# A change to a kernel

A Trainium2 kernel in raw Bass. Each change is traced through the code before it is run; then its result is given, and at the end why.

## The inputs

From the reference program:

~~~python
kernel_name = 'mk_conv_seq_d1_conv_nchw256_r4_248427'
_drawn_inputs = setup_inputs
def setup_inputs(seed: int=0):
    np.random.seed(seed)
    _w = jnp.asarray
    def _rec_inputs():
        import jax
        import jax.numpy as jnp
        _gk = jax.random.key(seed)
        x = 7.22e-05 + 1 * jax.random.normal(jax.random.fold_in(_gk, 1), (8, 64, 16, 16), jnp.float32)
        return x
    x = _rec_inputs()
    def _L0_conv_setup():
        import jax, jax.numpy as jnp
        import numpy as np
        EPS = 1e-05
        GROUPS = 32
        def group_norm(x, w, b):
            B, C, H, W = x.shape
            g = GROUPS
            xr = x.reshape(B, g, C // g, H * W)
            mean = xr.mean(axis=(2, 3), keepdims=True)
            var = xr.var(axis=(2, 3), keepdims=True)
            h = ((xr - mean) / jnp.sqrt(var + EPS)).reshape(B, C, H, W)
            return h * w[None, :, None, None] + b[None, :, None, None]
        key = jax.random.key(seed)
        ks = jax.random.split(key, 7)
        B, C, H, W = (8, 64, 16, 16)
        d = C // 8
        x = jax.random.normal(ks[0], (B, C, H, W), dtype=jnp.float32)
        norm_w = 1.0 + 0.1 * jax.random.normal(ks[1], (C,), dtype=jnp.float32)
        norm_b = 0.1 * jax.random.normal(ks[2], (C,), dtype=jnp.float32)
        s = 1.0 / np.sqrt(C)
        Wq = jax.random.normal(ks[3], (d, C), dtype=jnp.float32) * s
        Wk = jax.random.normal(ks[4], (d, C), dtype=jnp.float32) * s
        Wv = jax.random.normal(ks[5], (C, C), dtype=jnp.float32) * s
        Wproj = jax.random.normal(ks[6], (C, C), dtype=jnp.float32) * s
        gamma = jnp.full((1,), 0.5, dtype=jnp.float32)
        return {'x': x, 'norm_w': norm_w, 'norm_b': norm_b, 'Wq': Wq, 'Wk': Wk, 'Wv': Wv, 'Wproj': Wproj, 'gamma': gamma}
    _L0_conv_all = _L0_conv_setup()
    _L0_conv_in = {k: v for k, v in _L0_conv_all.items() if k in ('norm_w', 'norm_b', 'Wq', 'Wk', 'Wv', 'Wproj', 'gamma')}
    del _L0_conv_all
    return {'x': x, 'L0_conv_norm_w': _L0_conv_in['norm_w'], 'L0_conv_norm_b': _L0_conv_in['norm_b'], 'L0_conv_Wq': _L0_conv_in['Wq'], 'L0_conv_Wk': _L0_conv_in['Wk'], 'L0_conv_Wv': _L0_conv_in['Wv'], 'L0_conv_Wproj': _L0_conv_in['Wproj'], 'L0_conv_gamma': _L0_conv_in['gamma']}
def setup_inputs(seed=0):
    import zlib
    import numpy as np
    out = dict(_drawn_inputs(seed))
    spreads = {}
    factors = {'L0_conv_norm_w': 2.878}
    for name, (base, spread) in spreads.items():
        noise = np.random.default_rng([zlib.crc32(name.encode()), seed]).standard_normal(out[name].shape)
        drawn = base * np.exp(spread * noise) if base else spread * noise
        out[name] = jnp.asarray(drawn.astype(out[name].dtype))
    for name, factor in factors.items():
        out[name] = (out[name] * factor).astype(out[name].dtype)
    return out
~~~

## The kernel

This version passes the check below.

~~~python
from contextlib import ExitStack
import concourse.bass as bass
from concourse import mybir
ALU = mybir.AluOpType
ACT = mybir.ActivationFunctionType
AX_X = mybir.AxisListType.X
F32 = mybir.dt.float32
F32R = mybir.dt.float32r
BF16 = mybir.dt.bfloat16
B, C, HH, WW = 8, 64, 16, 16
N = HH * WW
GROUPS = 32
CPG = C // GROUPS
D = C // 8
EPS = 1e-5
SCALE = float(D) ** -0.5
P = 128
PAIRS = B // 2
QUADS = B // 4
UW = 2 * C
PARTS = 4
ROWS = PARTS * D
NH = N // P
NORM_W, NORM_B, GAMMA, QMASK, KMASK = range(5)
WQ = KMASK + 1
WK = WQ + 2 * ROWS
WV = WK + 2 * ROWS
WPROJ = WV + P
PACK_COLS = WPROJ + P
WARM = (3968, 640, 1536, 512, 1024)
def build_attention(nc, x, pack, out):
    x_pairs = x.rearrange("(j s) c n -> j (s c) n", s=2)
    out_pairs = out.rearrange("(j s) c n -> j (s c) n", s=2)
    with ExitStack() as ctx:
        def sb(name, shape, dt=F32):
            return ctx.enter_context(nc.sbuf_tensor(name, shape, dt))
        def bank(name):
            return ctx.enter_context(nc.psum_tensor(name, [P, 512], F32))
        def sem(name):
            return ctx.enter_context(nc.semaphore(name))
        X = sb("X", [P, PAIRS, N])
        par = sb("par", [P, PACK_COLS])
        zeros = sb("zeros", [P, 512], BF16)
        neg_half_g = sb("neg_half_g", [P, P])
        ident = sb("ident", [P, P])
        ident_r = sb("ident_r", [P, P], F32R)
        neg_ones = sb("neg_ones", [P, P], F32R)
        exponent = sb("exponent", [P, 2])
        warm_exp = sb("warm_exp", [P, 1])
        stats = sb("stats", [P, PAIRS, 6])
        mv = sb("mv", [P, PAIRS, 2])
        dev = sb("dev", [P, PAIRS])
        dev2 = sb("dev2", [P, PAIRS])
        var = sb("var", [P, PAIRS])
        negm_w = sb("negm_w", [P, PAIRS])
        rstd = sb("rstd", [P, PAIRS])
        mul = sb("mul", [P, PAIRS])
        add = sb("add", [P, PAIRS])
        H = sb("H", [P, PAIRS, N])
        WU = sb("WU", [P, P])
        QKhi = sb("QKhi", [P, QUADS, 2 * N], F32R)
        Qs = sb("Qs", [P, QUADS, N], F32R)
        Ks = sb("Ks", [P, QUADS, N], F32R)
        U = sb("U", [P, PAIRS, NH, 2, UW])
        mx = sb("mx", [P, PAIRS, 2, NH])
        MXC = sb("MXC", [P, PAIRS, NH, P], F32R)
        MXT = sb("MXT", [P, PAIRS, N], F32R)
        E = sb("E", [P, B, NH, N])
        rec = sb("rec", [P, PAIRS * NH, 2])
        Z = sb("Z", [P, PAIRS, NH, 2, C])
        Y = sb("Y", [P, PAIRS, N])
        bank_q, bank_k = bank("bank_q"), bank("bank_k")
        bank_m = bank("bank_m")
        bank_u = bank("bank_u")
        bank_st = [bank("st0"), bank("st1")]
        bank_s = [bank("s0"), bank("s1")]
        bank_gn = bank_st
        last = PAIRS - 1
        bank_pv = {(p, h): (bank_q, bank_u)[p % 2] if (p, h) != (last, 1) else bank_s[0] for p in range(PAIRS) for h in range(NH)}
        bank_t = {(p, h): bank_k if (p, h) != (last, 1) else bank_s[1] for p in range(PAIRS) for h in range(NH)}
        x_in = [sem(f"x_in{j}") for j in range(PAIRS)]
        par_in = sem("par_in")
        zeros_set, mxc_zeroed, neg_g_set, ident_set = sem("zeros_set"), sem("mxc_zeroed"), sem("neg_g_set"), sem("ident_set")
        exponent_set, identr_set = sem("exponent_set"), sem("identr_set")
        ones_set, pool_chain = sem("ones_set"), sem("pool_chain")
        stats_done, mv_done, group_stats = sem("stats_done"), sem("mv_done"), sem("group_stats")
        dev_done, dev2_done, var_done, negm_w_done = sem("dev_done"), sem("dev2_done"), sem("var_done"), sem("negm_w_done")
        rstd_done, mul_done, add_done = sem("rstd_done"), sem("mul_done"), sem("add_done")
        h_dve, h_act = sem("h_dve"), sem("h_act")
        wu_ready, wu_kept = sem("wu_ready"), sem("wu_kept")
        qk_ready, qk_high, qk_stacked = sem("qk_ready"), sem("qk_high"), sem("qk_stacked")
        u_ready, u_kept = sem("u_ready"), sem("u_kept")
        s_ready, max_done, max_high, max_cols = sem("s_ready"), sem("max_done"), sem("max_high"), sem("max_cols")
        max_turned, max_rows = sem("max_turned"), sem("max_rows")
        st_ready, exp_done = sem("st_ready"), sem("exp_done")
        pv_ready, rec_done, z_done, turned = sem("pv_ready"), sem("rec_done"), sem("z_done"), sem("turned")
        y_done, y_out = sem("y_done"), sem("y_out")
        block = ctx.enter_context(nc.Block())
        @block.sync
        def _(sp):
            for j in (0, 2):
                sp.dma_start(X[:, j, :], x_pairs[j]).then_inc(x_in[j], 16)
            for j in range(last):
                sp.wait_ge(y_done, NH * (j + 1))
                sp.dma_start(out_pairs[j], Y[:, j, :]).then_inc(y_out, 16)
            for h in range(NH):
                tokens = slice(h * P, (h + 1) * P)
                sp.wait_ge(y_done, NH * last + h + 1)
                sp.dma_start(out_pairs[last][:, tokens], Y[:, last, tokens]).then_inc(y_out, 16)
            sp.wait_ge(y_out, 16 * (last + NH))
        @block.gpsimd
        def _(pool):
            nc.gpsimd.memset(ident[:], 0.0).then_inc(pool_chain, 1)
            nc.gpsimd.memset(neg_half_g[:], -1.0 / CPG).then_inc(pool_chain, 1)
            pool.wait_ge(pool_chain, 1)
            nc.gpsimd.affine_select(out=ident[:], in_=ident[:], compare_op=ALU.not_equal, fill=1.0, base=0,
                                    pattern=[[-1, P]], channel_multiplier=1).then_inc(ident_set, 1)
            blocks = neg_half_g[:].rearrange("p (g c) -> p g c", c=CPG)
            pool.wait_ge(pool_chain, 2)
            nc.gpsimd.affine_select(out=blocks, in_=blocks, compare_op=ALU.is_ge, fill=0.0, base=0,
                                    pattern=[[-CPG, P // CPG], [0, CPG]], channel_multiplier=1).then_inc(pool_chain, 1)
            pool.wait_ge(pool_chain, 3)
            nc.gpsimd.affine_select(out=blocks, in_=blocks, compare_op=ALU.is_ge, fill=0.0, base=CPG - 1,
                                    pattern=[[CPG, P // CPG], [0, CPG]], channel_multiplier=-1).then_inc(neg_g_set, 1)
            nc.gpsimd.memset(exponent[:], -0.5).then_inc(exponent_set, 1)
            nc.gpsimd.memset(neg_ones[:].bitcast(F32), -1.0).then_inc(ones_set, 1)
            nc.gpsimd.memset(MXC[:].rearrange("p j h c -> p (j h c)").bitcast(F32), 0.0).then_inc(mxc_zeroed, 1)
            nc.gpsimd.memset(U[:].rearrange("p j h s c -> p (j h s) c")[:, :, C:UW], 1.0).then_inc(ones_set, 1)
            pool.wait_ge(exponent_set, 1)
            for q in range(QUADS):
                two = slice(2 * q, 2 * q + 2)
                pool.wait_ge(var_done, q + 1)
                nc.gpsimd.tensor_tensor(rstd[:, two], var[:, two], exponent[:], ALU.pow).then_inc(rstd_done, 1)
        @block.scalar
        def _(act):
            for j in (1, 3):
                act.dma_start(X[:, j, :], x_pairs[j]).then_inc(x_in[j], 16)
            act.dma_start(par[:], pack).then_inc(par_in, 16)
            act.wait_ge(zeros_set, 1)
            nc.scalar.activation(warm_exp[:], zeros[:, 0:1], ACT.Exp)
            def keep_high(q):
                for t, src in enumerate((bank_q, bank_k)):
                    act.wait_ge(qk_ready, 2 * q + t + 1)
                    nc.scalar.copy(QKhi[:, q, t * N:(t + 1) * N], src[:, 0:N]).then_inc(qk_high, 1)
            def norm_odd(q):
                j = 2 * q + 1
                act.wait_ge(mul_done, q + 1)
                act.wait_ge(add_done, 2 * q + 1)
                act.wait_ge(x_in[j], 16)
                nc.scalar.activation(H[:, j, :], X[:, j, :], ACT.Identity, bias=add[:, j:j + 1],
                                     scale=mul[:, j:j + 1]).then_inc(h_act, 1)
            def keep_u(q):
                act.wait_ge(u_ready, q + 1)
                nc.scalar.copy(U[:, 2 * q:2 * q + 2, :, :, 0:C].rearrange("p j h s c -> p (j h s) c"),
                               bank_u[:].rearrange("p (g c) -> p g c", c=C)).then_inc(u_kept, 1)
            def keep_max_rows(p):
                act.wait_ge(max_turned, p + 1)
                half = (p % 2) * N
                nc.scalar.copy(MXT[:, p, :], bank_m[:, half:half + N]).then_inc(max_rows, 1)
            def exps(b):
                act.wait_ge(st_ready, b + 1)
                nc.scalar.activation(E[:, b, :, :].rearrange("p h n -> p (h n)"), bank_st[b % 2][:], ACT.Exp,
                                     scale=SCALE).then_inc(exp_done, 1)
            def keep_wu():
                act.wait_ge(wu_ready, 1)
                nc.scalar.activation(WU[:], bank_m[:, 0:P], ACT.Copy,
                                     scale=par[:, GAMMA:GAMMA + 1]).then_inc(wu_kept, 1)
            act.wait_ge(ident_set, 1)
            nc.scalar.copy(ident_r[:], ident[:]).then_inc(identr_set, 1)
            norm_odd(0)
            keep_wu()
            norm_odd(1)
            keep_high(0)
            keep_u(0)
            keep_high(1)
            keep_u(1)
            for p in range(PAIRS):
                keep_max_rows(p)
                exps(2 * p)
                exps(2 * p + 1)
        @block.vector
        def _(dve):
            nc.vector.memset(zeros[:], 0.0).then_inc(zeros_set, 1)
            def channel_stats(q):
                for j in (2 * q, 2 * q + 1):
                    dve.wait_ge(x_in[j], 16)
                    nc.vector.bn_stats(stats[:, j, :], X[:, j, :]).then_inc(stats_done, 1)
                for j in (2 * q, 2 * q + 1):
                    dve.wait_ge(stats_done, j + 1)
                    nc.vector.bn_aggr(mv[:, j, :], stats[:, j, :]).then_inc(mv_done, 1)
            def group_var(q):
                two = slice(2 * q, 2 * q + 2)
                dve.wait_ge(group_stats, q + 1)
                neg = bank_gn[q][:, 0:4].rearrange("p (j t) -> p t j", t=2)
                nc.vector.tensor_tensor(dev[:, two], neg[:, 0, :], mv[:, two, 0], ALU.add).then_inc(dev_done, 1)
                dve.wait_ge(dev_done, q + 1)
                nc.vector.tensor_tensor(dev2[:, two], dev[:, two], dev[:, two], ALU.mult).then_inc(dev2_done, 1)
                dve.wait_ge(dev2_done, q + 1)
                nc.vector.scalar_tensor_tensor(out=var[:, two], in0=dev2[:, two], scalar=EPS, in1=neg[:, 1, :],
                                               op0=ALU.add, op1=ALU.subtract).then_inc(var_done, 1)
                if q == 0:
                    dve.wait_ge(par_in, 16)
                nc.vector.tensor_scalar(negm_w[:, two], neg[:, 0, :], par[:, NORM_W:NORM_W + 1], None,
                                        ALU.mult).then_inc(negm_w_done, 1)
            def affine(q):
                j = 2 * q
                dve.wait_ge(rstd_done, q + 1)
                nc.vector.tensor_scalar(mul[:, j:j + 2], rstd[:, j:j + 2], par[:, NORM_W:NORM_W + 1], None,
                                        ALU.mult).then_inc(mul_done, 1)
                dve.wait_ge(negm_w_done, q + 1)
                for i in (1, 0):
                    nc.vector.tensor_scalar(add[:, j + i:j + i + 1], negm_w[:, j + i:j + i + 1],
                                            rstd[:, j + i:j + i + 1], par[:, NORM_B:NORM_B + 1], ALU.mult,
                                            ALU.add).then_inc(add_done, 1)
                dve.wait_ge(mul_done, q + 1)
                dve.wait_ge(add_done, 2 * q + 2)
                nc.vector.tensor_scalar(H[:, j, :], X[:, j, :], mul[:, j:j + 1], add[:, j:j + 1], ALU.mult,
                                        ALU.add).then_inc(h_dve, 1)
            def stack(q):
                for t, (dst, src, mask) in enumerate(((Qs, bank_q, QMASK), (Ks, bank_k, KMASK))):
                    dve.wait_ge(qk_high, 2 * q + t + 1)
                    nc.vector.scalar_tensor_tensor(out=dst[:, q, :], in0=QKhi[:, q, t * N:(t + 1) * N].bitcast(F32),
                                                   scalar=par[:, mask:mask + 1], in1=src[:, 0:N],
                                                   op0=ALU.mult, op1=ALU.add).then_inc(qk_stacked, 1)
            def row_max(b):
                dve.wait_ge(s_ready, b + 1)
                nc.vector.tensor_reduce(mx[:, b // 2, b % 2, :], bank_s[b % 2][:].rearrange("p (h m) -> p h m", h=NH),
                                        AX_X, ALU.max).then_inc(max_done, 1)
            def split_max(p):
                r = 2 * ROWS * (p % 2)
                high = MXC[:, p, :, r:r + ROWS + 1:ROWS].rearrange("p h s -> p s h")
                low = MXC[:, p, :, r + 1:r + ROWS + 2:ROWS].rearrange("p h s -> p s h")
                if p == 0:
                    dve.wait_ge(mxc_zeroed, 1)
                dve.wait_ge(max_done, 2 * p + 2)
                nc.vector.tensor_copy(high, mx[:, p, :, :]).then_inc(max_high, 1)
                dve.wait_ge(max_high, p + 1)
                nc.vector.tensor_tensor(low, mx[:, p, :, :], high.bitcast(F32), ALU.subtract).then_inc(max_cols, 1)
            def normalize(p, h):
                k = NH * p + h
                dve.wait_ge(pv_ready, k + 1)
                pv = bank_pv[p, h][:, h * 2 * P:(h + 1) * 2 * P].rearrange("p (s c) -> p s c", c=P)
                nc.vector.reciprocal(rec[:, k, :].unsqueeze(2), pv[:, :, C:C + 1]).then_inc(rec_done, 1)
                dve.wait_ge(rec_done, k + 1)
                nc.vector.tensor_tensor(Z[:, p, h, :, :], pv[:, :, 0:C],
                                        rec[:, k, :].unsqueeze(2).to_broadcast([P, 2, C]), ALU.mult).then_inc(z_done, 1)
            def residual(p, h):
                dve.wait_ge(turned, NH * p + h + 1)
                tokens = slice(h * P, (h + 1) * P)
                nc.vector.tensor_tensor(Y[:, p, tokens], bank_t[p, h][:, tokens], X[:, p, tokens],
                                        ALU.add).then_inc(y_done, 1)
            channel_stats(0)
            channel_stats(1)
            group_var(0)
            group_var(1)
            affine(0)
            affine(1)
            stack(0)
            for p in range(PAIRS):
                row_max(2 * p)
                row_max(2 * p + 1)
                split_max(p)
                if p == 1:
                    stack(1)
                if p >= 2:
                    for h in range(NH):
                        normalize(p - 2, h)
                    for h in range(NH):
                        residual(p - 2, h)
            for p in range(PAIRS - 2, PAIRS):
                for h in range(NH):
                    normalize(p, h)
                for h in range(NH):
                    residual(p, h)
        @block.tensor
        def _(pe):
            pe.wait_ge(zeros_set, 1)
            def keep_warm(stage, bank):
                left = WARM[stage]
                while left > 0:
                    n = min(left, 512)
                    nc.tensor.matmul(bank[:, 0:n], zeros[:, 0:P], zeros[:, 0:n], start=True, stop=True)
                    left -= n
            def weights_u():
                pe.wait_ge(par_in, 16)
                nc.tensor.matmul(bank_m[:, 0:P], par[:, WV:WV + P], par[:, WPROJ:WPROJ + P], start=True,
                                 stop=True).then_inc(wu_ready, 1)
            def group_stats_of(q):
                if q == 0:
                    pe.wait_ge(neg_g_set, 1)
                pe.wait_ge(mv_done, 2 * q + 2)
                nc.tensor.matmul(bank_gn[q][:, 0:4], neg_half_g[:],
                                 mv[:, 2 * q:2 * q + 2, :].rearrange("p j t -> p (j t)"), start=True,
                                 stop=True).then_inc(group_stats, 1)
            def project_qk(q):
                if q == 0:
                    pe.wait_ge(par_in, 16)
                pe.wait_ge(h_dve, q + 1)
                pe.wait_ge(h_act, q + 1)
                if q >= 1:
                    pe.wait_ge(qk_stacked, 2 * q)
                for dst, w in ((bank_q, WQ), (bank_k, WK)):
                    for i, j in enumerate((2 * q, 2 * q + 1)):
                        mm = nc.tensor.matmul(dst[2 * ROWS * i:2 * ROWS * (i + 1), 0:N], par[:, w:w + 2 * ROWS],
                                              H[:, j, :], start=True, stop=True)
                    mm.then_inc(qk_ready, 1)
            def project_u(q):
                if q == 0:
                    pe.wait_ge(wu_kept, 1)
                else:
                    pe.wait_ge(u_kept, q)
                for i, j in enumerate((2 * q, 2 * q + 1)):
                    for h in range(NH):
                        k = (i * NH + h) * P
                        mm = nc.tensor.matmul(bank_u[:, k:k + P], H[:, j, h * P:(h + 1) * P], WU[:], start=True,
                                              stop=True)
                mm.then_inc(u_ready, 1)
            def scores_by_query(p):
                if p % 2 == 0:
                    pe.wait_ge(qk_stacked, p + 2)
                if p >= 1:
                    pe.wait_ge(max_done, 2 * p)
                for h in range(NH):
                    for b in (2 * p, 2 * p + 1):
                        r = ROWS * (b % 4)
                        mm = nc.tensor.matmul(bank_s[b % 2][:, h * N:(h + 1) * N],
                                              Qs[r:r + ROWS, b // 4, h * P:(h + 1) * P], Ks[r:r + ROWS, b // 4, :],
                                              start=True, stop=True)
                        if h == NH - 1:
                            mm.then_inc(s_ready, 1)
            def turn_max(p):
                if p == 0:
                    pe.wait_ge(identr_set, 1)
                else:
                    pe.wait_ge(max_rows, p)
                pe.wait_ge(max_cols, p + 1)
                half = (p % 2) * N
                for h in range(NH):
                    mm = nc.tensor.matmul(bank_m[:, half + h * P:half + (h + 1) * P], MXC[:, p, h, :], ident_r[:],
                                          start=True, stop=True)
                mm.then_inc(max_turned, 1)
            def scores_by_key(p):
                if p >= 1:
                    pe.wait_ge(exp_done, 2 * p)
                for h in range(NH):
                    for b in (2 * p, 2 * p + 1):
                        r = ROWS * (b % 4)
                        nc.tensor.matmul(bank_st[b % 2][:, h * N:(h + 1) * N], Ks[r:r + ROWS, b // 4, h * P:(h + 1) * P],
                                         Qs[r:r + ROWS, b // 4, :], start=(h == 0), stop=False, skip_group_check=True)
                if p == 0:
                    pe.wait_ge(ones_set, 1)
                pe.wait_ge(max_rows, p + 1)
                for h in range(NH):
                    for b in (2 * p, 2 * p + 1):
                        r = ROWS * (b % 4)
                        mm = nc.tensor.matmul(bank_st[b % 2][:, h * N:(h + 1) * N], neg_ones[r:r + 2, :],
                                              MXT[r:r + 2, p, :], start=False, stop=(h == NH - 1),
                                              skip_group_check=True)
                        if h == NH - 1:
                            mm.then_inc(st_ready, 1)
            def weigh_values(p, h):
                if h == 0:
                    if p == 0:
                        pe.wait_ge(ones_set, 2)
                        pe.wait_ge(qk_stacked, 2 * QUADS)
                    if p % 2 == 0:
                        pe.wait_ge(u_kept, p // 2 + 1)
                    if p >= 2:
                        pe.wait_ge(z_done, NH * (p - 1))
                for s in range(2):
                    b = 2 * p + s
                    if h == 0:
                        pe.wait_ge(exp_done, b + 1)
                    k = (2 * h + s) * P
                    for m in range(NH):
                        mm = nc.tensor.matmul(bank_pv[p, h][:, k:k + UW], E[:, b, m, h * P:(h + 1) * P],
                                              U[:, p, m, s, :], start=(m == 0), stop=(m == NH - 1))
                if p == last:
                    mm.then_inc(pv_ready, 1)
                elif h == NH - 1:
                    mm.then_inc(pv_ready, NH)
            def turn_output(p, h):
                pe.wait_ge(z_done, NH * p + h + 1)
                if p >= 1 and h == 0:
                    pe.wait_ge(y_done, NH * p)
                mm = nc.tensor.transpose(bank_t[p, h][:, h * P:(h + 1) * P],
                                         Z[:, p, h, :, :].rearrange("p s c -> p (s c)"), ident[:])
                if p == last:
                    mm.then_inc(turned, 1)
                elif h == NH - 1:
                    mm.then_inc(turned, NH)
            keep_warm(0, bank_s[0])
            group_stats_of(0)
            keep_warm(1, bank_s[0])
            group_stats_of(1)
            keep_warm(2, bank_s[0])
            weights_u()
            project_qk(0)
            project_u(0)
            keep_warm(3, bank_s[0])
            scores_by_query(0)
            project_qk(1)
            project_u(1)
            scores_by_query(1)
            turn_max(0)
            scores_by_key(0)
            keep_warm(4, bank_m)
            turn_max(1)
            for p in range(last):
                weigh_values(p, 0)
                if p + 2 < PAIRS:
                    scores_by_query(p + 2)
                scores_by_key(p + 1)
                weigh_values(p, 1)
                if p >= 1:
                    for h in range(NH):
                        turn_output(p - 1, h)
                if p + 2 < PAIRS:
                    turn_max(p + 2)
            weigh_values(last, 0)
            for h in range(NH):
                turn_output(last - 1, h)
            weigh_values(last, 1)
            for h in range(NH):
                turn_output(last, h)
def pack_parameters(norm_w, norm_b, Wq, Wk, Wv, Wproj, gamma, np):
    pack = np.zeros((P, PACK_COLS), np.float32)
    part = (np.arange(P) % ROWS) // D
    pack[:, QMASK] = np.where(part >= 2, -1.0, 0.0)
    pack[:, KMASK] = np.where(part % 2 == 1, -1.0, 0.0)
    for s in range(2):
        rows = slice(s * C, (s + 1) * C)
        pack[rows, NORM_W], pack[rows, NORM_B] = norm_w, norm_b
        for part in range(PARTS):
            k = s * ROWS + part * D
            pack[rows, WQ + k:WQ + k + D] = Wq.T
            pack[rows, WK + k:WK + k + D] = Wk.T
        pack[rows, WV + s * C:WV + (s + 1) * C] = Wv
        pack[rows, WPROJ + s * C:WPROJ + (s + 1) * C] = Wproj.T
    pack[:, GAMMA] = gamma[0]
    return pack
def kernel(x, L0_conv_norm_w, L0_conv_norm_b, L0_conv_Wq, L0_conv_Wk, L0_conv_Wv, L0_conv_Wproj, L0_conv_gamma):
    import numpy as np
    import concourse.bacc as bacc
    from concourse.bass_utils import run_bass_kernel_spmd
    x = np.ascontiguousarray(x).reshape(B, C, N)
    pack = pack_parameters(*(np.asarray(v) for v in (L0_conv_norm_w, L0_conv_norm_b, L0_conv_Wq, L0_conv_Wk,
                                                      L0_conv_Wv, L0_conv_Wproj, L0_conv_gamma)), np)
    nc = bacc.Bacc("TRN2", target_bir_lowering=False, num_devices=1)
    arrays = {"x_dram": x, "pack_dram": pack}
    args = [nc.dram_tensor(name, v.shape, F32, kind="ExternalInput").ap() for name, v in arrays.items()]
    out = nc.dram_tensor("out_dram", (B, C, N), F32, kind="ExternalOutput").ap()
    build_attention(nc, *args, out)
    got = run_bass_kernel_spmd(nc, [arrays], core_ids=[0])
    return got.results[0]["out_dram"].reshape(B, C, HH, WW)
~~~

## The check

Each version is built for the chip and then run in the instruction-level simulator with its race detector on. The run must end, and the outputs must be finite and agree with the reference within bounds. A version can fail by a data race, a semaphore race, a deadlock, NaN or inf, wrong values, a read of memory that it has not written, or a refusal by the build. The simulator fills memory that was never written with NaN and refuses most reads of bytes that still belong to an earlier tile. The race detector takes semaphore waits and drains, with what follows from them, as order. Queue order serves between TensorE's matmuls and transposes, except in the row-tile case below; on another engine it does not order a compute instruction's write after an earlier compute instruction's read, whatever the distance. It also counts as data races, when nothing orders them, two engines on one PSUM bank and 32-partition quadrant, reads included; two matmuls from different row tiles of one tiling mode into one bank and quadrant; and two Pool instructions in which different Q7 cores both read or both write the same 16 partitions, the cores being counted from each operand's start partition. A wait on an engine's compute instruction covers its earlier compute instructions. Most reads of SBUF or PSUM bytes last written under another tensor's name are refused, padding included.

## Change 1, to the kernel above

~~~diff
--- before.py
+++ after.py
@@ -17,7 +17,6 @@
 P = 128
 PAIRS = B // 2
 QUADS = B // 4
-UW = 2 * C
 PARTS = 4
 ROWS = PARTS * D
 NH = N // P
@@ -43,8 +42,6 @@
         zeros = sb("zeros", [P, 512], BF16)
         neg_half_g = sb("neg_half_g", [P, P])
         ident = sb("ident", [P, P])
-        ident_r = sb("ident_r", [P, P], F32R)
-        neg_ones = sb("neg_ones", [P, P], F32R)
         exponent = sb("exponent", [P, 2])
         warm_exp = sb("warm_exp", [P, 1])
         stats = sb("stats", [P, PAIRS, 6])
@@ -61,28 +58,28 @@
         QKhi = sb("QKhi", [P, QUADS, 2 * N], F32R)
         Qs = sb("Qs", [P, QUADS, N], F32R)
         Ks = sb("Ks", [P, QUADS, N], F32R)
-        U = sb("U", [P, PAIRS, NH, 2, UW])
-        mx = sb("mx", [P, PAIRS, 2, NH])
-        MXC = sb("MXC", [P, PAIRS, NH, P], F32R)
-        MXT = sb("MXT", [P, PAIRS, N], F32R)
+        WQS = sb("WQS", [P, 2 * ROWS])
+        U = sb("U", [P, PAIRS, NH, P])
+        negmax = sb("negmax", [P, B, NH])
+        den = sb("den", [P, B, NH])
+        rec = sb("rec", [P, B, NH])
         E = sb("E", [P, B, NH, N])
-        rec = sb("rec", [P, PAIRS * NH, 2])
-        Z = sb("Z", [P, PAIRS, NH, 2, C])
+        A = sb("A", [P, B, NH, N])
+        AT = sb("AT", [P, B, NH, N])
         Y = sb("Y", [P, PAIRS, N])
-        bank_q, bank_k = bank("bank_q"), bank("bank_k")
-        bank_m = bank("bank_m")
+        bank_t = [bank("t0"), bank("t1")]
+        bank_q, bank_k = bank_t
+        bank_s = [bank(f"s{i}") for i in range(4)]
         bank_u = bank("bank_u")
-        bank_st = [bank("st0"), bank("st1")]
-        bank_s = [bank("s0"), bank("s1")]
-        bank_gn = bank_st
+        bank_o = bank("bank_o")
+        bank_pv = [bank_o, bank_u]
+        bank_gn = [bank_s[3], bank_s[2]]
+        bank_m = bank_o
         last = PAIRS - 1
-        bank_pv = {(p, h): (bank_q, bank_u)[p % 2] if (p, h) != (last, 1) else bank_s[0] for p in range(PAIRS) for h in range(NH)}
-        bank_t = {(p, h): bank_k if (p, h) != (last, 1) else bank_s[1] for p in range(PAIRS) for h in range(NH)}
         x_in = [sem(f"x_in{j}") for j in range(PAIRS)]
         par_in = sem("par_in")
-        zeros_set, mxc_zeroed, neg_g_set, ident_set = sem("zeros_set"), sem("mxc_zeroed"), sem("neg_g_set"), sem("ident_set")
-        exponent_set, identr_set = sem("exponent_set"), sem("identr_set")
-        ones_set, pool_chain = sem("ones_set"), sem("pool_chain")
+        zeros_set, neg_g_set, ident_set = sem("zeros_set"), sem("neg_g_set"), sem("ident_set")
+        exponent_set, wq_scaled, pool_chain = sem("exponent_set"), sem("wq_scaled"), sem("pool_chain")
         stats_done, mv_done, group_stats = sem("stats_done"), sem("mv_done"), sem("group_stats")
         dev_done, dev2_done, var_done, negm_w_done = sem("dev_done"), sem("dev2_done"), sem("var_done"), sem("negm_w_done")
         rstd_done, mul_done, add_done = sem("rstd_done"), sem("mul_done"), sem("add_done")
@@ -90,10 +87,10 @@
         wu_ready, wu_kept = sem("wu_ready"), sem("wu_kept")
         qk_ready, qk_high, qk_stacked = sem("qk_ready"), sem("qk_high"), sem("qk_stacked")
         u_ready, u_kept = sem("u_ready"), sem("u_kept")
-        s_ready, max_done, max_high, max_cols = sem("s_ready"), sem("max_done"), sem("max_high"), sem("max_cols")
-        max_turned, max_rows = sem("max_turned"), sem("max_rows")
-        st_ready, exp_done = sem("st_ready"), sem("exp_done")
-        pv_ready, rec_done, z_done, turned = sem("pv_ready"), sem("rec_done"), sem("z_done"), sem("turned")
+        s_ready, max_done, exp_done = sem("s_ready"), sem("max_done"), sem("exp_done")
+        rec_done, normed_even, normed_odd = sem("rec_done"), sem("normed_even"), sem("normed_odd")
+        turned, at_even, at_odd = sem("turned"), sem("at_even"), sem("at_odd")
+        pv_ready = sem("pv_ready")
         y_done, y_out = sem("y_done"), sem("y_out")
         block = ctx.enter_context(nc.Block())
         @block.sync
@@ -101,11 +98,11 @@
             for j in (0, 2):
                 sp.dma_start(X[:, j, :], x_pairs[j]).then_inc(x_in[j], 16)
             for j in range(last):
-                sp.wait_ge(y_done, NH * (j + 1))
+                sp.wait_ge(y_done, j + 1)
                 sp.dma_start(out_pairs[j], Y[:, j, :]).then_inc(y_out, 16)
             for h in range(NH):
                 tokens = slice(h * P, (h + 1) * P)
-                sp.wait_ge(y_done, NH * last + h + 1)
+                sp.wait_ge(y_done, PAIRS + h)
                 sp.dma_start(out_pairs[last][:, tokens], Y[:, last, tokens]).then_inc(y_out, 16)
             sp.wait_ge(y_out, 16 * (last + NH))
         @block.gpsimd
@@ -123,14 +120,18 @@
             nc.gpsimd.affine_select(out=blocks, in_=blocks, compare_op=ALU.is_ge, fill=0.0, base=CPG - 1,
                                     pattern=[[CPG, P // CPG], [0, CPG]], channel_multiplier=-1).then_inc(neg_g_set, 1)
             nc.gpsimd.memset(exponent[:], -0.5).then_inc(exponent_set, 1)
-            nc.gpsimd.memset(neg_ones[:].bitcast(F32), -1.0).then_inc(ones_set, 1)
-            nc.gpsimd.memset(MXC[:].rearrange("p j h c -> p (j h c)").bitcast(F32), 0.0).then_inc(mxc_zeroed, 1)
-            nc.gpsimd.memset(U[:].rearrange("p j h s c -> p (j h s) c")[:, :, C:UW], 1.0).then_inc(ones_set, 1)
+            pool.wait_ge(par_in, 16)
+            nc.gpsimd.tensor_scalar(WQS[:], par[:, WQ:WQ + 2 * ROWS], SCALE, None, ALU.mult).then_inc(wq_scaled, 1)
             pool.wait_ge(exponent_set, 1)
             for q in range(QUADS):
                 two = slice(2 * q, 2 * q + 2)
                 pool.wait_ge(var_done, q + 1)
                 nc.gpsimd.tensor_tensor(rstd[:, two], var[:, two], exponent[:], ALU.pow).then_inc(rstd_done, 1)
+            for b in range(1, B, 2):
+                pool.wait_ge(rec_done, b + 1)
+                for h in range(NH):
+                    nc.gpsimd.tensor_scalar(A[:, b, h, :], E[:, b, h, :], rec[:, b, h:h + 1], None,
+                                            ALU.mult).then_inc(normed_odd, 1)
         @block.scalar
         def _(act):
             for j in (1, 3):
@@ -151,22 +152,20 @@
                                      scale=mul[:, j:j + 1]).then_inc(h_act, 1)
             def keep_u(q):
                 act.wait_ge(u_ready, q + 1)
-                nc.scalar.copy(U[:, 2 * q:2 * q + 2, :, :, 0:C].rearrange("p j h s c -> p (j h s) c"),
-                               bank_u[:].rearrange("p (g c) -> p g c", c=C)).then_inc(u_kept, 1)
-            def keep_max_rows(p):
-                act.wait_ge(max_turned, p + 1)
-                half = (p % 2) * N
-                nc.scalar.copy(MXT[:, p, :], bank_m[:, half:half + N]).then_inc(max_rows, 1)
+                nc.scalar.copy(U[:, 2 * q:2 * q + 2, :, :].rearrange("p j h c -> p (j h c)"), bank_u[:]).then_inc(u_kept, 1)
             def exps(b):
-                act.wait_ge(st_ready, b + 1)
-                nc.scalar.activation(E[:, b, :, :].rearrange("p h n -> p (h n)"), bank_st[b % 2][:], ACT.Exp,
-                                     scale=SCALE).then_inc(exp_done, 1)
+                act.wait_ge(max_done, b + 1)
+                for h in range(NH):
+                    nc.scalar.activation(E[:, b, h, :], bank_s[b % 4][:, h * N:(h + 1) * N], ACT.Exp,
+                                         bias=negmax[:, b, h:h + 1], accum_out=den[:, b, h:h + 1]).then_inc(exp_done, 1)
+            def keep_turned(b):
+                act.wait_ge(turned, b + 1)
+                nc.scalar.copy(AT[:, b, :, :].rearrange("p m n -> p (m n)"),
+                               bank_t[b % 2][:]).then_inc((at_even, at_odd)[b % 2], 1)
             def keep_wu():
                 act.wait_ge(wu_ready, 1)
                 nc.scalar.activation(WU[:], bank_m[:, 0:P], ACT.Copy,
                                      scale=par[:, GAMMA:GAMMA + 1]).then_inc(wu_kept, 1)
-            act.wait_ge(ident_set, 1)
-            nc.scalar.copy(ident_r[:], ident[:]).then_inc(identr_set, 1)
             norm_odd(0)
             keep_wu()
             norm_odd(1)
@@ -174,10 +173,12 @@
             keep_u(0)
             keep_high(1)
             keep_u(1)
-            for p in range(PAIRS):
-                keep_max_rows(p)
-                exps(2 * p)
-                exps(2 * p + 1)
+            exps(0)
+            exps(1)
+            for b in range(2, B):
+                exps(b)
+                keep_turned(b - 2)
+            keep_turned(B - 2)
         @block.vector
         def _(dve):
             nc.vector.memset(zeros[:], 0.0).then_inc(zeros_set, 1)
@@ -224,30 +225,22 @@
                                                    op0=ALU.mult, op1=ALU.add).then_inc(qk_stacked, 1)
             def row_max(b):
                 dve.wait_ge(s_ready, b + 1)
-                nc.vector.tensor_reduce(mx[:, b // 2, b % 2, :], bank_s[b % 2][:].rearrange("p (h m) -> p h m", h=NH),
-                                        AX_X, ALU.max).then_inc(max_done, 1)
-            def split_max(p):
-                r = 2 * ROWS * (p % 2)
-                high = MXC[:, p, :, r:r + ROWS + 1:ROWS].rearrange("p h s -> p s h")
-                low = MXC[:, p, :, r + 1:r + ROWS + 2:ROWS].rearrange("p h s -> p s h")
-                if p == 0:
-                    dve.wait_ge(mxc_zeroed, 1)
-                dve.wait_ge(max_done, 2 * p + 2)
-                nc.vector.tensor_copy(high, mx[:, p, :, :]).then_inc(max_high, 1)
-                dve.wait_ge(max_high, p + 1)
-                nc.vector.tensor_tensor(low, mx[:, p, :, :], high.bitcast(F32), ALU.subtract).then_inc(max_cols, 1)
-            def normalize(p, h):
-                k = NH * p + h
-                dve.wait_ge(pv_ready, k + 1)
-                pv = bank_pv[p, h][:, h * 2 * P:(h + 1) * 2 * P].rearrange("p (s c) -> p s c", c=P)
-                nc.vector.reciprocal(rec[:, k, :].unsqueeze(2), pv[:, :, C:C + 1]).then_inc(rec_done, 1)
-                dve.wait_ge(rec_done, k + 1)
-                nc.vector.tensor_tensor(Z[:, p, h, :, :], pv[:, :, 0:C],
-                                        rec[:, k, :].unsqueeze(2).to_broadcast([P, 2, C]), ALU.mult).then_inc(z_done, 1)
-            def residual(p, h):
-                dve.wait_ge(turned, NH * p + h + 1)
-                tokens = slice(h * P, (h + 1) * P)
-                nc.vector.tensor_tensor(Y[:, p, tokens], bank_t[p, h][:, tokens], X[:, p, tokens],
+                nc.vector.tensor_reduce(negmax[:, b, :], bank_s[b % 4][:].rearrange("p (h m) -> p h m", h=NH),
+                                        AX_X, ALU.max, negate=True).then_inc(max_done, 1)
+            def reciprocal(b):
+                dve.wait_ge(exp_done, NH * (b + 1))
+                nc.vector.reciprocal(rec[:, b, :], den[:, b, :]).then_inc(rec_done, 1)
+            def normalize(b):
+                dve.wait_ge(rec_done, b + 1)
+                for h in range(NH):
+                    nc.vector.tensor_scalar(A[:, b, h, :], E[:, b, h, :], rec[:, b, h:h + 1], None,
+                                            ALU.mult).then_inc(normed_even, 1)
+            def keep_turned(b):
+                dve.wait_ge(turned, b + 1)
+                nc.vector.tensor_copy(AT[:, b, :, :].rearrange("p m n -> p (m n)"), bank_t[b % 2][:]).then_inc(at_odd, 1)
+            def residual(p, tokens, n):
+                dve.wait_ge(pv_ready, n)
+                nc.vector.tensor_tensor(Y[:, p, tokens], bank_pv[p % 2][:, tokens], X[:, p, tokens],
                                         ALU.add).then_inc(y_done, 1)
             channel_stats(0)
             channel_stats(1)
@@ -259,19 +252,17 @@
             for p in range(PAIRS):
                 row_max(2 * p)
                 row_max(2 * p + 1)
-                split_max(p)
-                if p == 1:
+                if p == 0:
                     stack(1)
                 if p >= 2:
-                    for h in range(NH):
-                        normalize(p - 2, h)
-                    for h in range(NH):
-                        residual(p - 2, h)
-            for p in range(PAIRS - 2, PAIRS):
-                for h in range(NH):
-                    normalize(p, h)
-                for h in range(NH):
-                    residual(p, h)
+                    residual(p - 2, slice(0, N), p - 1)
+                reciprocal(2 * p)
+                normalize(2 * p)
+                reciprocal(2 * p + 1)
+            residual(last - 1, slice(0, N), last)
+            keep_turned(B - 1)
+            for h in range(NH):
+                residual(last, slice(h * P, (h + 1) * P), PAIRS + h)
         @block.tensor
         def _(pe):
             pe.wait_ge(zeros_set, 1)
@@ -294,15 +285,14 @@
                                  stop=True).then_inc(group_stats, 1)
             def project_qk(q):
                 if q == 0:
-                    pe.wait_ge(par_in, 16)
+                    pe.wait_ge(wq_scaled, 1)
                 pe.wait_ge(h_dve, q + 1)
                 pe.wait_ge(h_act, q + 1)
                 if q >= 1:
                     pe.wait_ge(qk_stacked, 2 * q)
-                for dst, w in ((bank_q, WQ), (bank_k, WK)):
+                for dst, w in ((bank_q, WQS[:]), (bank_k, par[:, WK:WK + 2 * ROWS])):
                     for i, j in enumerate((2 * q, 2 * q + 1)):
-                        mm = nc.tensor.matmul(dst[2 * ROWS * i:2 * ROWS * (i + 1), 0:N], par[:, w:w + 2 * ROWS],
-                                              H[:, j, :], start=True, stop=True)
+                        mm = nc.tensor.matmul(dst[2 * ROWS * i:2 * ROWS * (i + 1), 0:N], w, H[:, j, :], start=True, stop=True)
                     mm.then_inc(qk_ready, 1)
             def project_u(q):
                 if q == 0:
@@ -318,77 +308,43 @@
             def scores_by_query(p):
                 if p % 2 == 0:
                     pe.wait_ge(qk_stacked, p + 2)
-                if p >= 1:
-                    pe.wait_ge(max_done, 2 * p)
-                for h in range(NH):
-                    for b in (2 * p, 2 * p + 1):
-                        r = ROWS * (b % 4)
-                        mm = nc.tensor.matmul(bank_s[b % 2][:, h * N:(h + 1) * N],
+                for b in (2 * p, 2 * p + 1):
+                    if p >= 2:
+                        pe.wait_ge(exp_done, NH * (b - 3))
+                    r = ROWS * (b % 4)
+                    for h in range(NH):
+                        mm = nc.tensor.matmul(bank_s[b % 4][:, h * N:(h + 1) * N],
                                               Qs[r:r + ROWS, b // 4, h * P:(h + 1) * P], Ks[r:r + ROWS, b // 4, :],
                                               start=True, stop=True)
-                        if h == NH - 1:
-                            mm.then_inc(s_ready, 1)
-            def turn_max(p):
+                    mm.then_inc(s_ready, 1)
+            def turn_attention(b):
+                if b == 0:
+                    pe.wait_ge(ident_set, 1)
+                    pe.wait_ge(qk_stacked, 2 * QUADS)
+                if b >= 2:
+                    pe.wait_ge((at_even, at_odd)[b % 2], b // 2)
+                for h in range(NH):
+                    pe.wait_ge((normed_even, normed_odd)[b % 2], NH * (b // 2) + h + 1)
+                    for m in range(NH):
+                        mm = nc.tensor.transpose(bank_t[b % 2][:, m * N + h * P:m * N + (h + 1) * P],
+                                                 A[:, b, h, m * P:(m + 1) * P], ident[:])
+                mm.then_inc(turned, 1)
+            def weigh_values(p, tokens):
+                pe.wait_ge(at_even, p + 1)
+                pe.wait_ge(at_odd, p + 1)
+                if p % 2 == 0:
+                    pe.wait_ge(u_kept, p // 2 + 1)
                 if p == 0:
-                    pe.wait_ge(identr_set, 1)
-                else:
-                    pe.wait_ge(max_rows, p)
-                pe.wait_ge(max_cols, p + 1)
-                half = (p % 2) * N
-                for h in range(NH):
-                    mm = nc.tensor.matmul(bank_m[:, half + h * P:half + (h + 1) * P], MXC[:, p, h, :], ident_r[:],
-                                          start=True, stop=True)
-                mm.then_inc(max_turned, 1)
-            def scores_by_key(p):
-                if p >= 1:
-                    pe.wait_ge(exp_done, 2 * p)
-                for h in range(NH):
-                    for b in (2 * p, 2 * p + 1):
-                        r = ROWS * (b % 4)
-                        nc.tensor.matmul(bank_st[b % 2][:, h * N:(h + 1) * N], Ks[r:r + ROWS, b // 4, h * P:(h + 1) * P],
-                                         Qs[r:r + ROWS, b // 4, :], start=(h == 0), stop=False, skip_group_check=True)
-                if p == 0:
-                    pe.wait_ge(ones_set, 1)
-                pe.wait_ge(max_rows, p + 1)
-                for h in range(NH):
-                    for b in (2 * p, 2 * p + 1):
-                        r = ROWS * (b % 4)
-                        mm = nc.tensor.matmul(bank_st[b % 2][:, h * N:(h + 1) * N], neg_ones[r:r + 2, :],
-                                              MXT[r:r + 2, p, :], start=False, stop=(h == NH - 1),
-                                              skip_group_check=True)
-                        if h == NH - 1:
-                            mm.then_inc(st_ready, 1)
-            def weigh_values(p, h):
-                if h == 0:
-                    if p == 0:
-                        pe.wait_ge(ones_set, 2)
-                        pe.wait_ge(qk_stacked, 2 * QUADS)
-                    if p % 2 == 0:
-                        pe.wait_ge(u_kept, p // 2 + 1)
-                    if p >= 2:
-                        pe.wait_ge(z_done, NH * (p - 1))
-                for s in range(2):
-                    b = 2 * p + s
-                    if h == 0:
-                        pe.wait_ge(exp_done, b + 1)
-                    k = (2 * h + s) * P
-                    for m in range(NH):
-                        mm = nc.tensor.matmul(bank_pv[p, h][:, k:k + UW], E[:, b, m, h * P:(h + 1) * P],
-                                              U[:, p, m, s, :], start=(m == 0), stop=(m == NH - 1))
-                if p == last:
-                    mm.then_inc(pv_ready, 1)
-                elif h == NH - 1:
-                    mm.then_inc(pv_ready, NH)
-            def turn_output(p, h):
-                pe.wait_ge(z_done, NH * p + h + 1)
-                if p >= 1 and h == 0:
-                    pe.wait_ge(y_done, NH * p)
-                mm = nc.tensor.transpose(bank_t[p, h][:, h * P:(h + 1) * P],
-                                         Z[:, p, h, :, :].rearrange("p s c -> p (s c)"), ident[:])
-                if p == last:
-                    mm.then_inc(turned, 1)
-                elif h == NH - 1:
-                    mm.then_inc(turned, NH)
+                    pe.wait_ge(wu_kept, 1)
+                if p == 1:
+                    pe.wait_ge(u_kept, QUADS)
+                if p >= 2:
+                    pe.wait_ge(y_done, p - 1)
+                for m in range(NH):
+                    for i in range(2):
+                        mm = nc.tensor.matmul(bank_pv[p % 2][i * C:(i + 1) * C, tokens], U[:, p, m, i * C:(i + 1) * C],
+                                              AT[:, 2 * p + i, m, tokens], start=(m == 0), stop=(m == NH - 1))
+                mm.then_inc(pv_ready, 1)
             keep_warm(0, bank_s[0])
             group_stats_of(0)
             keep_warm(1, bank_s[0])
@@ -402,27 +358,16 @@
             project_qk(1)
             project_u(1)
             scores_by_query(1)
-            turn_max(0)
-            scores_by_key(0)
-            keep_warm(4, bank_m)
-            turn_max(1)
             for p in range(last):
-                weigh_values(p, 0)
+                turn_attention(2 * p)
+                turn_attention(2 * p + 1)
                 if p + 2 < PAIRS:
                     scores_by_query(p + 2)
-                scores_by_key(p + 1)
-                weigh_values(p, 1)
-                if p >= 1:
-                    for h in range(NH):
-                        turn_output(p - 1, h)
-                if p + 2 < PAIRS:
-                    turn_max(p + 2)
-            weigh_values(last, 0)
+                weigh_values(p, slice(0, N))
+            turn_attention(2 * last)
+            turn_attention(2 * last + 1)
             for h in range(NH):
-                turn_output(last - 1, h)
-            weigh_values(last, 1)
-            for h in range(NH):
-                turn_output(last, h)
+                weigh_values(last, slice(h * P, (h + 1) * P))
 def pack_parameters(norm_w, norm_b, Wq, Wk, Wv, Wproj, gamma, np):
     pack = np.zeros((P, PACK_COLS), np.float32)
     part = (np.arange(P) % ROWS) // D
~~~

### Trace

1. Hunks in order.
- Constants: `UW` goes.
- SBUF: `ident_r`, `neg_ones`, `mx`, `MXC`, `MXT`, `Z` go; `WQS`, `negmax`, `den`, `A`, `AT` come; `U` and `rec` change shape.
- PSUM: `t0`,`t1` (also q,k), `s0..s3`, `bank_u`, `bank_o` (also m). `bank_gn` is s3,s2; `bank_pv` is o,u.
- Semaphores: `wq_scaled`, `normed_even/odd`, `at_even/odd` are new.
- SP: waits on `y_done` become j+1 and 4+h.
- Pool: forms `WQS`, normalizes odd batches.
- ACT: `exps` reads `bank_s` with bias and `accum_out`; `keep_turned` is new.
- DVE: negated row max, `reciprocal`, `normalize`, one `keep_turned`, a new `residual`.
- PE: `project_qk` uses `WQS`; `scores_by_query`, `turn_attention` and `weigh_values` replace the by-key path.

2. Space and legality. PSUM holds 2+4+1+1 = 8 banks of 2 KiB, exactly 16 KiB. SBUF: E, A and AT are 8·2·256·4 = 16 KiB each, and the rest is a few tens of KiB; the total is far from the limit. `WQS` is fp32 [128,64], the same type and width as the old slice of `par`. Pool touches only SBUF (`par`, `WQS`, `A`, `E`, `rec`). Each transpose is fp32 into an fp32 bank. `negate=True` and `accum_out` are builder options on engines that offer them. Nothing here points to a refusal.

3. Does `project_qk(0)` still see `par`? Its wait is now `wq_scaled` >= 1, whose Pool instruction follows `pool.wait_ge(par_in, 16)`. `weights_u` on PE waits for `par_in` as well. Closed by either line.

4. Early banks. `group_stats_of(0)` writes s3 and `group_stats_of(1)` writes s2; DVE reads them in `group_var`. The next writers are the matmuls of `scores_by_query(1)`, b=2,3. PE has by then waited for `qk_stacked` 2 in `scores_by_query(0)`, a DVE instruction later than both `group_var` calls. Warm matmuls use s0, before b=0. Closed.

5. Row tiles. b uses rows 32·(b%4) and bank `s[b%4]`, so b=0 and b=4 share row tile 0 and s0, while b=3 and b=7 share row tile 96 and s3. No bank gets two row tiles of 32 rows. Closed.

6. Score bank reuse. For b=4 the wait is `exp_done` >= 2·(4-3)=2, both exps of b=0; for b=7 it is 8, both exps of b=3. DVE's `row_max(b)` precedes `exps(b)` through `max_done` >= b+1. Thus DVE and ACT never read the bank together, and PE's new write follows both. Closed.

7. Is `at_odd`, raised by two engines, ambiguous? ACT raises it for b=1,3,5; DVE raises it for b=7. `turn_attention(7)` waits for 3. DVE's increment needs `turned` >= 8, which comes from that same `turn_attention(7)`, so the first three increments are ACT's alone. `weigh_values(last)` waits for 4, which needs all of them. `at_even` is ACT's alone, 4 in all. No semaphore race.

8. t banks. b=0 writes t0 after `qk_stacked` >= 4, so both stacks are over, and ACT's `keep_high` precedes them by `qk_high`. b=2 waits `at_even` >= 1; b=6 waits `at_even` >= 3; b=7 waits `at_odd` >= 3. Each follows the copy that last read the bank. Closed.

9. Deadlock trial.
- First trip: DVE does `row_max(0)`, `row_max(1)`, then `stack(1)`, which needs ACT's `keep_high(1)`, fed by `project_qk(1)`; PE's wait there is `qk_stacked` 2, already met. ACT finishes `keep_u(1)`, then `exps(0)`, `exps(1)`. DVE gets `exp_done` 2 and 4. PE turns 0 and 1, with Pool having `rec_done` 2.
- Middle: `scores_by_query(2)` needs `exp_done` 2 and 4, met. `weigh_values(0)` needs `at_odd` 1, which ACT gives after `exps(3)`, fed by `row_max(3)`. DVE's `residual(0)` then gets `pv_ready` 1.
- Last: `weigh_values(2)` needs `at_odd` 3, after `exps(7)`, fed by `row_max(7)`, fed by `scores_by_query(3)`, issued before `weigh_values(1)`. DVE's `keep_turned(7)` needs `turned` 8, and `turn_attention(7)` needs `normed_odd` 8 from Pool. It all advances.

10. Values. `WQS` carries SCALE, so scores are scaled, and `negmax` is of the same scores; exp(s-max) and its sum are consistent. Transposes put A[query h, key m] at `bank_t[:, m*N + h*P]`, keys on partitions, matching `AT[:, b, m, tokens]`. `U[:, p, m, i*C:(i+1)*C]` is keys by channels of sample i. The product is channels by tokens, as `Y` and `X` are laid out. In `weigh_values` the two samples lie on partitions 0-63 and 64-127, separate quadrants, so one start does not clear the other's bits. Values hold.

11. Output bank reuse. `bank_o` first held WU, read by ACT; `weigh_values(0)` waits `wu_kept`. `bank_u` is written by p=1 after `u_kept` >= 2. p=2 waits `y_done` >= 1, which is `residual(0)`; p=3 waits `y_done` >= 2, which is `residual(1)`. These pass.

12. The last pair is cut in two. Is the second half held back from the reader of the first? `bank_pv[3 % 2]` is `bank_u` for both halves. `pv_ready` is 3 after p=2; `weigh_values(last, 0:128)` makes it 4. DVE's `residual(last, 0:128, PAIRS + 0)` waits for 4 and then reads `bank_u[:, 0:128]` on 128 partitions. PE goes straight to `weigh_values(last, 128:256)`, with waits `at_even` >= 4, `at_odd` >= 4 and `y_done` >= 2. All were met before the first half. DVE's latest instruction covered by them is `keep_turned(7)`, which precedes that residual. PE then writes `bank_u[:, 128:256]`, all four quadrants. The columns differ, but the bank and quadrants are the same. The Trainium skill's PSUM page says such accesses by two engines must be ordered by bank and quadrant, disjoint columns included. The version before the change placed the last pair's second half in `bank_s[0]`; that separation is gone. Not closed.

13. Other tails. SP waits `y_done` 1,2,3, then 4 and 5; five residuals give exactly these. `residual(2)` reads `bank_o`, and PE's next products go to `bank_u`: different banks.

14. Forecast. The build should accept, no wait cycle exists and values trace correctly. One fault stands: DVE's read of `bank_u` for the last pair's first half and PE's matmuls of its second half have no order between them on any schedule. The race detector should report a PSUM bank conflict.

Verdict before the run: it fails with a data race (chance of passing: 4 in 100).

### Result

The version failed with a data race.

~~~text
PsumBankConflict: PSUM bank conflict (core 0): DVE READ(bank_u) and the earlier PE WRITE(bank_u) both use PSUM bank 6, partitions 0-31, and nothing orders them: the earlier instruction is PE instruction #100 and engine DVE is only synchronized with PE instructions through #97.
Prior Instruction I-439 :  PE Matmult out=[dt.float32@bank_u_set+128:[[512, 64], [1, 128]]] in=[dt.float32@AT_set+3456:[[4096, 128], [1, 128]], dt.float32@U_set+896:[[1024, 128], [1, 64]]] start_tensor_calc=False stop_tensor_calc=True tile_size=(128, 64) tile_position=(0, 0) 
Current Instruction I-275 : DVE TensorTensor wait:S[pv_ready]>=4 out=[dt.float32@Y_set+768:[[1024, 128], [1, 128]]] in=[dt.float32@bank_u_set:[[512, 128], [1, 128]], dt.float32@X_set+768:[[1024, 128], [1, 128]]] op=AluOpType.add  update:S[y_done]++1
~~~

## Trying a fix

Step 12 found it: DVE I-275 (`pv_ready` >= 4, known PE order through #97) reads `bank_u`, bank 6, while PE #100, I-439, writes columns 128-255 for the last second half. A separate bank for that half removes the shared bank without making PE wait for the first residual.

~~~diff
--- before.py
+++ after.py
@@ -241,5 +241,6 @@
             def residual(p, tokens, n):
                 dve.wait_ge(pv_ready, n)
-                nc.vector.tensor_tensor(Y[:, p, tokens], bank_pv[p % 2][:, tokens], X[:, p, tokens],
+                pv = bank_s[0] if tokens.start else bank_pv[p % 2]
+                nc.vector.tensor_tensor(Y[:, p, tokens], pv[:, tokens], X[:, p, tokens],
                                         ALU.add).then_inc(y_done, 1)
             channel_stats(0)
@@ -331,4 +332,5 @@
                 mm.then_inc(turned, 1)
             def weigh_values(p, tokens):
+                pv = bank_s[0] if tokens.start else bank_pv[p % 2]
                 pe.wait_ge(at_even, p + 1)
                 pe.wait_ge(at_odd, p + 1)
@@ -343,5 +345,5 @@
                 for m in range(NH):
                     for i in range(2):
-                        mm = nc.tensor.matmul(bank_pv[p % 2][i * C:(i + 1) * C, tokens], U[:, p, m, i * C:(i + 1) * C],
+                        mm = nc.tensor.matmul(pv[i * C:(i + 1) * C, tokens], U[:, p, m, i * C:(i + 1) * C],
                                               AT[:, 2 * p + i, m, tokens], start=(m == 0), stop=(m == NH - 1))
                 mm.then_inc(pv_ready, 1)
~~~

Only the slice starting at 128 selects `bank_s[0]`, on both PE and DVE. Its last earlier users are b=4's matmuls, `row_max(4)` and `exps(4)`; `at_even` >= 4 comes from ACT's `keep_turned(6)`, later than all of them. The second residual still waits for `pv_ready` 5. No count or allocation changes. The remaining risk is a hidden fault elsewhere, such as in the new numerics; the traced order leaves a pass likely. Chance of passing: 91 in 100.

The patched version passed the check.

The pass confirms that the separate bank closes the conflict and that no other fault stops the run; the patched version was not run on a chip. The patch cures the fault: the first residual and the second half's matmuls may still overlap, now in different banks. It adds no wait and gives up no part of the change. Keeping `bank_u` and waiting for `y_done` 4 before the second half would also mend it, at the price of that overlap.

## Why change 1 failed

Accesses of two engines to PSUM are kept apart by bank and quadrant, not by address: the check states it, and so does the PSUM page of the Trainium skill. Before the change, `bank_pv` and `bank_t` gave the last pair's second half other banks than its first half; the change put both halves' products in `bank_u`. The same page reports `PSUM_COLLISION`, wrong read data and status 1004 for overlapping accesses, so on a chip the failing version could give these when the two overlap; it was not run there.

The trace in hindsight. The forecast was right, and step 12 decided it: it looked for a wait that holds the second half back from the first half's reader and found none. The first run ended at this late residual, which settles the doubt of step 2 about a build refusal. The patched version keeps the lines behind steps 3 to 10 and passes, which supports their closures and the values of step 10. The reuse of `bank_o` and `bank_u` in step 11 also stands there unchanged.

To carry over. When a change splits one output into pieces with their own ready counts, check that each piece lies in another PSUM bank, or in other quadrants of the bank, than the one its predecessor's reader still uses, or that the writer waits for that reader; disjoint columns do not help.
